# RoPE rotation reordered to multiply before the half swap, with engine schedules rearranged and two tail FFN steps moved from Pool to Vector

A Trainium2 kernel in raw Bass, reviewed for correctness before it was run.

## The reference

~~~python
import numpy as np
import jax
import jax.numpy as jnp
def _softmax(x, axis=-1):
    return jax.nn.softmax(x, axis=axis)
def _gelu(x):
    return jax.nn.gelu(x, approximate=True)
def _silu(x):
    return jax.nn.silu(x)
def _sigmoid(x):
    return jax.nn.sigmoid(x)
def _layernorm(x, axis=-1, eps=1e-05):
    m = jnp.mean(x, axis=axis, keepdims=True)
    v = jnp.var(x, axis=axis, keepdims=True)
    return (x - m) / jnp.sqrt(v + eps)
def _scatter_add(tgt, idx, src, axis=0):
    return tgt.at[idx].add(src)
def _segment_sum(src, seg, n):
    return jax.ops.segment_sum(src, seg, n)
kernel_name = 'mk_xattn_ffn_d1_seqx_r8_3e4707'
def setup_inputs(seed: int=0):
    np.random.seed(seed)
    _w = jnp.asarray
    def _rec_inputs():
        import jax
        import jax.numpy as jnp
        _rk = jax.random.key(seed)
        x = -0.0003929 + 0.9999 * jax.random.normal(jax.random.fold_in(_rk, 1), (32, 64, 512), jnp.float32)
        _lenS = 64 - jax.random.randint(jax.random.fold_in(_rk, 7), (32,), 0, max(1, 64 // 4) + 1, jnp.int32)
        _lenS2 = 64 - jax.random.randint(jax.random.fold_in(_rk, 8), (32,), 0, max(1, 64 // 4) + 1, jnp.int32)
        _ctx_4096P = jax.random.normal(jax.random.fold_in(_rk, 11), (32, 16, 512), jnp.float32)
        _ctx_4096c = jax.random.dirichlet(jax.random.fold_in(_rk, 511), 0.3 * jnp.ones((16,), jnp.float32), (32, 64))
        _ctx_4096t = jnp.einsum('bsk,bkd->bsd', _ctx_4096c, _ctx_4096P)
        _ctx_4096t = _ctx_4096t * jax.lax.rsqrt(jnp.mean(jnp.square(_ctx_4096t)) + 1e-12) * 0.953939
        ctx_4096 = 2.81802e-05 + 1.00001 * (_ctx_4096t + 0.3 * jax.random.normal(jax.random.fold_in(_rk, 611), (32, 64, 512), jnp.float32))
        pos_BxS2 = jnp.broadcast_to(jnp.arange(64, dtype=jnp.int32), (32, 64))
        _validS = jnp.arange(64)[None, :] < _lenS[:, None]
        _validS2 = jnp.arange(64)[None, :] < _lenS2[:, None]
        _causal = jnp.tril(jnp.ones((64, 64), dtype=bool))
        mask_BxSxS2_ik0 = jnp.where(jnp.broadcast_to(_validS2[:, None, :], (32, 64, 64)), 0, 1).astype(jnp.int32)
        return (x, ctx_4096, pos_BxS2, mask_BxSxS2_ik0)
    x, ctx_4096, pos_BxS2, mask_BxSxS2_ik0 = _rec_inputs()
    def _L0_xattn_setup():
        import jax, jax.numpy as jnp
        import numpy as np
        B, S, E = (2, 256, 512)
        H, KVH, D = (32, 8, 128)
        GROUPS = H // KVH
        MAX_POS = 512
        ROPE_THETA = 10000.0
        def _rope_tables(max_pos, dim, theta):
            inv_freq = 1.0 / theta ** (jnp.arange(0, dim, 2, dtype=jnp.float32) / dim)
            t = jnp.arange(max_pos, dtype=jnp.float32)
            freqs = jnp.einsum('i,j->ij', t, inv_freq)
            emb = jnp.concatenate([freqs, freqs], axis=-1)
            return (jnp.cos(emb), jnp.sin(emb))
        def _rotate_half(x):
            x1, x2 = (x[..., :x.shape[-1] // 2], x[..., x.shape[-1] // 2:])
            return jnp.concatenate([-x2, x1], axis=-1)
        key = jax.random.key(seed)
        ks = jax.random.split(key, 8)
        scale_w = 1.0 / np.sqrt(E)
        query = jax.random.normal(ks[0], (B, S, E), dtype=jnp.float32)
        k_in = jax.random.normal(ks[1], (B, S, E), dtype=jnp.float32)
        v_in = jax.random.normal(ks[2], (B, S, E), dtype=jnp.float32)
        position_ids = jnp.broadcast_to(jnp.arange(S, dtype=jnp.int64), (B, S))
        src_mask = jnp.tril(jnp.ones((S, S), dtype=jnp.int32))
        src_mask = jnp.broadcast_to(src_mask, (B, S, S))
        Wq = jax.random.normal(ks[3], (E, H * D), dtype=jnp.float32) * scale_w
        Wk = jax.random.normal(ks[4], (E, KVH * D), dtype=jnp.float32) * scale_w
        Wv = jax.random.normal(ks[5], (E, KVH * D), dtype=jnp.float32) * scale_w
        Wo = jax.random.normal(ks[6], (H * D, E), dtype=jnp.float32) * scale_w
        return {'query': query, 'key': k_in, 'value': v_in, 'position_ids': position_ids, 'src_mask': src_mask, 'Wq': Wq, 'Wk': Wk, 'Wv': Wv, 'Wo': Wo}
    _L0_xattn_all = _L0_xattn_setup()
    _L0_xattn_in = {k: v for k, v in _L0_xattn_all.items() if k in ('Wq', 'Wk', 'Wv', 'Wo')}
    del _L0_xattn_all
    def _L0_ffn_setup():
        import jax, jax.numpy as jnp
        import numpy as np
        @jax.custom_vjp
        def ste_sign(w):
            return jnp.sign(w)
        def _ste_fwd(w):
            return (jnp.sign(w), w)
        def _ste_bwd(w, g):
            mask = ((w > -1) & (w < 1)).astype(g.dtype)
            return (g * mask,)
        ste_sign.defvjp(_ste_fwd, _ste_bwd)
        key = jax.random.key(seed)
        k = jax.random.split(key, 6)
        B, S, H, O, E = (4, 256, 512, 512, 8)
        return {'x': jax.random.normal(k[0], (B, S, H), dtype=jnp.float32), 'weight': jax.random.normal(k[1], (O, H), dtype=jnp.float32) * 0.02, 'bias': jax.random.normal(k[2], (O,), dtype=jnp.float32) * 0.02, 'gate_w': jax.random.normal(k[3], (E, H), dtype=jnp.float32) * 0.02, 'in_channel_scale': jax.random.normal(k[4], (E, H), dtype=jnp.float32), 'out_channel_scale': jax.random.normal(k[5], (E, O), dtype=jnp.float32)}
    _L0_ffn_all = _L0_ffn_setup()
    _L0_ffn_in = {k: v for k, v in _L0_ffn_all.items() if k in ('weight', 'bias', 'gate_w', 'in_channel_scale', 'out_channel_scale')}
    del _L0_ffn_all
    return {'x': x, 'ctx_4096': ctx_4096, 'pos_BxS2': pos_BxS2, 'mask_BxSxS2_ik0': mask_BxSxS2_ik0, 'L0_xattn_Wq': _L0_xattn_in['Wq'], 'L0_xattn_Wk': _L0_xattn_in['Wk'], 'L0_xattn_Wv': _L0_xattn_in['Wv'], 'L0_xattn_Wo': _L0_xattn_in['Wo'], 'L0_ffn_weight': _L0_ffn_in['weight'], 'L0_ffn_bias': _L0_ffn_in['bias'], 'L0_ffn_gate_w': _L0_ffn_in['gate_w'], 'L0_ffn_in_channel_scale': _L0_ffn_in['in_channel_scale'], 'L0_ffn_out_channel_scale': _L0_ffn_in['out_channel_scale']}
def reference(x, ctx_4096, pos_BxS2, mask_BxSxS2_ik0, L0_xattn_Wq, L0_xattn_Wk, L0_xattn_Wv, L0_xattn_Wo, L0_ffn_weight, L0_ffn_bias, L0_ffn_gate_w, L0_ffn_in_channel_scale, L0_ffn_out_channel_scale):
    import jax
    import jax.numpy as jnp
    def _L0_xattn_ref(query, key, value, position_ids, src_mask, Wq, Wk, Wv, Wo):
        import jax, jax.numpy as jnp
        import numpy as np
        B, S, E = (2, 256, 512)
        H, KVH, D = (32, 8, 128)
        GROUPS = H // KVH
        MAX_POS = 512
        ROPE_THETA = 10000.0
        def _rope_tables(max_pos, dim, theta):
            inv_freq = 1.0 / theta ** (jnp.arange(0, dim, 2, dtype=jnp.float32) / dim)
            t = jnp.arange(max_pos, dtype=jnp.float32)
            freqs = jnp.einsum('i,j->ij', t, inv_freq)
            emb = jnp.concatenate([freqs, freqs], axis=-1)
            return (jnp.cos(emb), jnp.sin(emb))
        def _rotate_half(x):
            x1, x2 = (x[..., :x.shape[-1] // 2], x[..., x.shape[-1] // 2:])
            return jnp.concatenate([-x2, x1], axis=-1)
        nb, q_len, _ = query.shape
        q = (query @ Wq).reshape(nb, q_len, H, D).transpose(0, 2, 1, 3)
        k = (key @ Wk).reshape(nb, q_len, KVH, D).transpose(0, 2, 1, 3)
        v = (value @ Wv).reshape(nb, q_len, KVH, D).transpose(0, 2, 1, 3)
        cos_t, sin_t = _rope_tables(MAX_POS, D, ROPE_THETA)
        cos = cos_t[position_ids][:, None]
        sin = sin_t[position_ids][:, None]
        q = q * cos + _rotate_half(q) * sin
        k = k * cos + _rotate_half(k) * sin
        k = jnp.repeat(k, GROUPS, axis=1)
        v = jnp.repeat(v, GROUPS, axis=1)
        scores = jnp.einsum('bhqd,bhkd->bhqk', q, k) / jnp.sqrt(jnp.float32(D))
        mask = src_mask[:, None]
        scores = jnp.where(mask == 0, jnp.float32(-1000000000.0), scores)
        attn = jax.nn.softmax(scores, axis=-1)
        x = jnp.einsum('bhqk,bhkd->bhqd', attn, v)
        x = x.transpose(0, 2, 1, 3).reshape(nb, q_len, H * D)
        return x @ Wo
    def _L0_ffn_ref(x, weight, bias, gate_w, in_channel_scale, out_channel_scale):
        import jax, jax.numpy as jnp
        import numpy as np
        @jax.custom_vjp
        def ste_sign(w):
            return jnp.sign(w)
        def _ste_fwd(w):
            return (jnp.sign(w), w)
        def _ste_bwd(w, g):
            mask = ((w > -1) & (w < 1)).astype(g.dtype)
            return (g * mask,)
        ste_sign.defvjp(_ste_fwd, _ste_bwd)
        B, S, H = x.shape
        xf = x.reshape(-1, H)
        router_logits = xf @ gate_w.T
        routing = jax.nn.softmax(router_logits.astype(jnp.float32), axis=1).astype(x.dtype)
        in_scale = routing @ in_channel_scale
        out_scale = routing @ out_channel_scale
        wb = ste_sign(weight)
        out = xf * in_scale @ wb.T * out_scale + bias
        return out.reshape(B, S, -1)
    x = x + _L0_xattn_ref(_layernorm(x, axis=-1), ctx_4096, ctx_4096, pos_BxS2, mask_BxSxS2_ik0, L0_xattn_Wq, L0_xattn_Wk, L0_xattn_Wv, L0_xattn_Wo)
    x = x + _L0_ffn_ref(_layernorm(x, axis=-1), L0_ffn_weight, L0_ffn_bias, L0_ffn_gate_w, L0_ffn_in_channel_scale, L0_ffn_out_channel_scale)
    return x
_drawn_inputs = setup_inputs
def setup_inputs(seed=0):
    import zlib
    import numpy as np
    out = dict(_drawn_inputs(seed))
    spreads = {}
    factors = {'L0_ffn_bias': 8.0}
    for name, (base, spread) in spreads.items():
        noise = np.random.default_rng([zlib.crc32(name.encode()), seed]).standard_normal(out[name].shape)
        drawn = base * np.exp(spread * noise) if base else spread * noise
        out[name] = jnp.asarray(drawn.astype(out[name].dtype))
    for name, factor in factors.items():
        out[name] = (out[name] * factor).astype(out[name].dtype)
    return out
~~~

## The kernel before

This version passed the check below.

Parts that the change does not touch are left out, as marked.

~~~python
import concourse.bass as bass
from concourse import mybir
from contextlib import ExitStack
F32 = mybir.dt.float32
F32R = mybir.dt.float32r
I32 = mybir.dt.int32
ALU = mybir.AluOpType
ACT = mybir.ActivationFunctionType
AX = mybir.AxisListType
def attention_ffn(nc, x, ctx_in, pos, mask, wq, wk, wv, wo, ffn_w, ffn_bias, gate_w, in_scale, out_scale,
                  rope, out):
    B, S, E = x.shape
    D = 128
    H, KVH = wq.shape[1] // D, wk.shape[1] // D
    HG = H // KVH
    NE = gate_w.shape[0]
    MAXPOS = rope.shape[0]
    P = 128
    EC = E // P
    QT = 4
    TILES = B * S // P
    PAIRS = TILES // QT
    BT = PAIRS * P
    SLOTS = QT * KVH
    KQ = 1 + HG
    PROJ = KQ + 1
    CH = PROJ + HG
    RING = 5
    WRING = 3
    TJ = 2
    SCALE = float(D) ** -0.5
    MASKED = -1.0e9 / SCALE
    EPS = 1e-5
    STREAM = [0, 1, 2, 3, 6, 4, 7, 5, 8, 9]
    PLACE = [STREAM.index(c) for c in range(CH)]
# ... lines 36 to 44 left out
    with stack:
        def sb(name, shape, dt=F32):
            return stack.enter_context(nc.sbuf_tensor(name, shape, dt))
        def sem(name):
            return stack.enter_context(nc.semaphore(name))
# ... lines 50 to 56 left out
        qT = sb("qT", [P, HG // 2, 2 * BT])
        kT = sb("kT", [P, BT])
        vT = sb("vT", [P, BT])
        v_hi, v_lo = (sb(n, [P, PAIRS, D], F32R) for n in ("v_hi", "v_lo"))
        oT_hi, oT_lo = (sb(n, [P, PAIRS, HG, P], F32R) for n in ("oT_hi", "oT_lo"))
        scores = sb("scores", [P, PAIRS, 2 * P])
        msk = sb("msk", [P, PAIRS, P], I32)
        probs = sb("probs", [P, 2, 2, 2, S])
        pT_hi, pT_lo = (sb(n, [P, 2, 2 * P], F32R) for n in ("pT_hi", "pT_lo"))
        swp = sb("swp", [P, 2, BT])
        rot = sb("rot", [P, BT])
        ident = sb("ident", [P, P])
        smax = sb("smax", [P, 2, 4])
        ssum = sb("ssum", [P, 2, 4])
        srec = sb("srec", [P, 2, 4])
        c_tile, x_tile, f_tile, fT = (sb(n, [P, E]) for n in ("c_tile", "x_tile", "f_tile", "fT"))
        rows = sb("rows", [P, 2 * P])
        pos_i = sb("pos_i", [P, TILES], I32)
        pos_f, pos_w = sb("pos_f", [P, TILES]), sb("pos_w", [P, TILES])
        pos_one, pos_first = sb("pos_one", [P, 1], I32), sb("pos_first", [P, PAIRS], I32)
# ... lines 77 to 95 left out
        chunk = [stack.enter_context(nc.psum_tensor(f"chunk{i}", [P, 512], F32)) for i in range(3)]
        sc_ps, tr_ps, aux = (stack.enter_context(nc.psum_tensor(n, [P, 512], F32)) for n in ("sc_ps", "tr_ps", "aux"))
        o_ps = [stack.enter_context(nc.psum_tensor(f"o_ps{i}", [P, 512], F32)) for i in range(2)]
        C_BANK, X_BANK = [aux, sc_ps, tr_ps, o_ps[0]], [chunk[0], chunk[2], o_ps[1], aux]
        ROWS_BANK, SGN_BANK, GATE_BANK = [sc_ps, tr_ps], [sc_ps, tr_ps, o_ps[0], aux], o_ps[1]
        x_first = [x_tile, f_tile, fT, y]
        class FfnBuffers:
            def __init__(self, stat, mv, var, rstd, bank, tile, tile_T, route, routeT, rexp, rmax, rsum, rrec, xs_hi, xs_lo, y):
                self.stat, self.mv, self.var, self.rstd = stat, mv, var, rstd
                self.bank, self.tile, self.tile_T = bank, tile, tile_T
                self.route, self.routeT, self.rexp = route, routeT, rexp
                self.rmax, self.rsum, self.rrec = rmax, rsum, rrec
                self.xs_hi, self.xs_lo, self.y = xs_hi, xs_lo, y
        in_slot = FfnBuffers(f_stat[:, :], f_mv[:, :], f_var[:, :], f_rstd[:, :], aux[:, :], f_tile[:, :], fT[:, :], route[:, :], routeT[:, :], rexp[:, :],
                             rmax[:, :], rsum[:, :], rrec[:, :], xs_hi[:, :], xs_lo[:, :], y[:, :])
        at_end = [FfnBuffers(s_stat[:, p, :], s_mv[:, p, :], s_var[:, p:p + 1], s_rstd[:, p:p + 1],
                             [aux, sc_ps, tr_ps, o_ps[0]][p][:, :], raw[:, p, :], four_tiles[:, p, :],
                             swp[:, 0, bass.ts(p, P)], cT_hi[:, p, 0:P], rot[:, 32 * p:32 * p + NE],
                             rot[:, P + 4 * p:P + 4 * p + 1], rot[:, P + 4 * p + 1:P + 4 * p + 2],
                             rot[:, P + 4 * p + 2:P + 4 * p + 3],
                             xT_hi[:, p, 0:E], xT_lo[:, p, 0:E],
                             (cosT if p < 2 else sinT)[:, bass.ts(p % 2, E)]) for p in range(PAIRS)]
        OUT_BANK = [0, 1, 2, 0]
        PROJ_BANK = [1, 2, 0, 1, 2, 1]
        raw_in = [sem(f"raw_in{r}") for r in range(RING)]
        x_in, c_in, rows_in, mask_in, res_in = (sem(n) for n in ("x_in", "c_in", "rows_in", "mask_in", "res_in"))
        pos_in, gate_in, fw_in, sc_in, bias_in = (sem(n) for n in ("pos_in", "gate_in", "fw_in", "sc_in", "bias_in"))
        out_done = sem("out_done")
        c_first_in, x_first_in = ([sem(f"{n}{p}") for p in range(PAIRS)] for n in ("c_first_in", "x_first_in"))
        pos_first_ok, rows_first_in, route_ok = sem("pos_first_ok"), sem("rows_first_in"), sem("route_ok")
        waits_passed, ident_ok, zeros_ok, consts = (sem(n) for n in ("waits_passed", "ident_ok", "zeros_ok", "consts"))
        pos1, pos2, gate_tr, gate_ok = (sem(n) for n in ("pos1", "pos2", "gate_tr", "gate_ok"))
        fw_neg, fw_sgn, fw_tr, fw_ok, sc_hi, sc_lo = (sem(n) for n in ("fw_neg", "fw_sgn", "fw_tr", "fw_ok", "sc_hi", "sc_lo"))
        wsplit_hi, wsplit_lo = sem("wsplit_hi"), sem("wsplit_lo")
        proj_done, outproj_done = sem("proj_done"), sem("outproj_done")
        swapped, cos_done, sin_done, roped = sem("swapped"), sem("cos_done"), sem("sin_done"), sem("roped")
        vT_ok, v_tr, v_h, v_ok = sem("vT_ok"), sem("v_tr"), sem("v_h"), sem("v_ok")
        scores_done, masked, maxed, shifted = sem("scores_done"), sem("masked"), sem("maxed"), sem("shifted")
        exped, summed, recd, probs_ok = sem("exped"), sem("summed"), sem("recd"), sem("probs_ok")
        probs_tr, pT_h, pT_l = sem("probs_tr"), sem("pT_h"), sem("pT_l")
        pv_done, o_hi, o_lo, added, fill_ok = (sem(n) for n in ("pv_done", "o_hi", "o_lo", "added", "fill_ok"))
        pos_ok, rows_tr, rope_ok = sem("pos_ok"), sem("rows_tr"), sem("rope_ok")
        x_st1, x_st2, x_st3, x_st4, xn_ok = (sem(n) for n in ("x_st1", "x_st2", "x_st3", "x_st4", "xn_ok"))
        x_tr, x_hi, x_lo, c_tr, c_hi, c_lo = (sem(n) for n in ("x_tr", "x_hi", "x_lo", "c_tr", "c_hi", "c_lo"))
        f_st1, f_st2, f_st3, f_st4, fn_ok = (sem(n) for n in ("f_st1", "f_st2", "f_st3", "f_st4", "fn_ok"))
# ... lines 141 to 144 left out
        LAST_STEPS = 8
        block = stack.enter_context(nc.Block())
        class Slot:
            def __init__(self, q, g, ffn, intake, residual=False):
                self.q, self.g = q, g
                self.U = q * KVH + g
# ... lines 151 to 267 left out
        def _(pool):
# ... lines 269 to 306 left out
            def add_residual(f, place, b):
                wait_alone(pool, y_mul, f + 1)
                nc.gpsimd.tensor_tensor(b.y, b.y, row(acc, place), ALU.add).then_inc(y_ok, 1)
            def slot(s):
                t, f, residual = jobs_of(s)
# ... lines 312 to 324 left out
                if s.first_proj:
                    wait_alone(pool, rows_tr, PAIRS)
                    nc.gpsimd.memset(scores[:, :, :], MASKED).then_inc(fill_ok, 1)
                if s.ffn:
                    xs_lo_split(f[0], in_slot)
# ... lines 330 to 336 left out
                if s.new_mask:
                    wait_alone(pool, shifted, s.U * PAIRS)
                    nc.gpsimd.memset(scores[:, :, :], MASKED).then_inc(fill_ok, 1)
                if s.number == SLOTS:
                    for n in range(HG):
                        split_lo(s, n)
            def last_step(s, step, p):
                f, place, b = last_tile(p)
                if step == 0 and p == 0:
                    wait_alone(pool, roped, SLOTS * KQ)
                    nc.gpsimd.memset(swp[:, 0, :], 0.0).then_inc(route_ok, 1)
                if step == 0:
                    f_root(f, b)
                if step == 1:
                    add_bias(f, place)
                if step == 5:
                    xs_lo_split(f, b)
                if step == 6:
                    add_residual(f, place, b)
            run_slots(pool, slot, last_step)
        @block.scalar
        def _(act):
            def copy(dst, src):
                return nc.scalar.activation(dst, src, ACT.Copy)
            def split_hi(s, n):
                c = STREAM[n] if s.proj else PROJ + n
                r = n % RING
                act.wait_ge(raw_in[r], 16 * ((CH // RING) * s.U + n // RING + 1))
                if c < PROJ:
                    if not (s.first_proj and c < WRING):
                        act.wait_ge(proj_done, s.U * PROJ + c - WRING + 1)
                    hi = flat(w_hi[:, c % WRING, :, :])
                else:
                    if s.wo:
                        act.wait_ge(outproj_done, (s.U - 1) * PAIRS)
                    hi = wo_hi[:, c - PROJ, :]
                copy(hi, raw[:, r, :]).then_inc(wsplit_hi, 1)
            def v_in_rows(s):
                act.wait_ge(v_tr, s.U)
                if not s.first_attn:
                    act.wait_ge(pv_done, (s.U - 1) * PAIRS)
                copy(flat2(v_hi), tr_ps[:, :]).then_inc(v_h, 1)
            def exp_pair(s, p):
                act.wait_ge(shifted, (s.U - 1) * PAIRS + p + 1)
                e = probs[:, p % 2, :, :, :].rearrange("p a b t -> p (a b t)")
                nc.scalar.activation(e, e, ACT.Exp, scale=SCALE).then_inc(exped, 1)
            def pT_hi_split(s, p):
                n = (s.U - 1) * PAIRS + p
                act.wait_ge(probs_tr, n + 1)
                if not (s.first_attn and p == 0):
                    act.wait_ge(pv_done, n)
                copy(pT_hi[0:S, 0, :], tr_ps[0:S, 0:2 * P])
                copy(pT_hi[S:P, 1, :], tr_ps[S:P, 0:2 * P]).then_inc(pT_h, 1)
            def out_hi(s, p):
                act.wait_ge(pv_done, (s.U - 1) * PAIRS + p + 1)
                if not s.first_attn:
                    act.wait_ge(outproj_done, (s.U - 2) * PAIRS + p + 1)
                copy(oT_hi[:, p, :, :].rearrange("p h (b s) -> p b h s", b=2),
                     o_ps[p % 2][:, :].rearrange("p (b h s) -> p b h s", b=2, h=HG)).then_inc(o_hi, 1)
            def swap(s, j):
                bank = chunk[PROJ_BANK[j]]
                act.wait_ge(proj_done, s.U * PROJ + j + 1)
                if j >= 2:
                    act.wait_ge(roped, s.U * KQ + j - 1)
                elif not s.first_proj:
                    act.wait_ge(roped, s.U * KQ - j)
                b = swp[:, j % 2, :]
                copy(b[0:D // 2, :], bank[D // 2:D, :])
                copy(b[D // 2:D, :], bank[0:D // 2, :]).then_inc(swapped, 1)
            def v_out(s):
                act.wait_ge(proj_done, (s.U + 1) * PROJ)
                if s.first_proj:
                    act.wait_ge(sc_lo, 2)
                else:
                    act.wait_ge(v_tr, s.U)
                copy(vT[:, :], chunk[PROJ_BANK[PROJ - 1]][:, :]).then_inc(vT_ok, 1)
            def c_split(t, place):
                act.wait_ge(c_tr, t + 1)
                copy(cT_hi[:, :, span(place * P, P)], by_chunk(aux)).then_inc(c_hi, 1)
            def rope_tables(t, place):
                act.wait_ge(rows_tr, t + 1)
                copy(cosT[:, span(place * P, P)], aux[:, 0:P])
                copy(sinT[:, span(place * P, P)], aux[:, P:2 * P]).then_inc(rope_ok, 1)
            def x_split(t, place):
                act.wait_ge(x_tr, t + 1)
                copy(xT_hi[:, :, span(place * P, P)], by_chunk(aux)).then_inc(x_hi, 1)
            def f_transposed(f, b):
                act.wait_ge(fn_tr, f + 1)
                copy(b.tile_T, b.bank).then_inc(fn_T, 1)
            def router_exp(f, b):
                act.wait_ge(rm_ok, f + 1)
                nc.scalar.activation(b.rexp, b.bank[:, 0:NE], ACT.Exp, bias=b.rmax, accum_out=b.rsum).then_inc(re_ok, 1)
            def route_hi(f, b):
                act.wait_ge(rt_tr, f + 1)
                copy(b.routeT, b.bank[:, 0:P]).then_inc(rt_hi, 1)
            def xs_split(f, b):
                act.wait_ge(xs_ok, f + 1)
                copy(b.xs_hi, b.tile_T).then_inc(xs_h, 1)
            def out_scales(f, b):
                act.wait_ge(osc_done, f + 1)
                if b is in_slot:
                    act.wait_ge(out_done, 16 * (f + 1))
                copy(b.y, b.bank).then_inc(osc_ok, 1)
            def store(f, b):
                act.wait_ge(y_ok, f + 1)
                nc.scalar.dma_start(row_of(out_t, f), b.y).then_inc(out_done, 16)
            def load_residual(t, place):
                nc.scalar.dma_start(row(acc, place), row_of(x_t, t)).then_inc(res_in, 16)
            def slot(s):
                t, f, residual = jobs_of(s)
# ... lines 447 to 472 left out
                if s.ffn:
                    router_exp(f[0], in_slot)
                if s.attn:
                    out_hi(s, 0)
                if s.number == SLOTS:
                    for n in range(HG):
                        split_hi(s, n)
                if s.attn:
                    pT_hi_split(s, 2)
                if s.proj:
                    swap(s, 0)
                if s.attn:
                    out_hi(s, 1)
                if s.proj:
                    split_hi(s, 3)
                    split_hi(s, 4)
                if s.attn:
                    pT_hi_split(s, 3)
                if s.proj:
                    swap(s, 1)
                if s.ffn:
                    route_hi(f[0], in_slot)
                if s.attn:
                    out_hi(s, 2)
                if s.proj:
                    split_hi(s, 5)
                    split_hi(s, 6)
                    swap(s, 2)
                if s.attn:
                    out_hi(s, 3)
                if s.proj:
                    split_hi(s, 7)
                if s.first_proj:
                    ffn_constants()
                if s.ffn:
                    xs_split(f[0], in_slot)
                    out_scales(f[0], in_slot)
                if s.proj:
                    swap(s, 3)
                    split_hi(s, 8)
                    split_hi(s, 9)
# ... lines 514 to 518 left out
                if s.residual:
                    load_residual(*residual)
            def last_step(s, step, p):
                f, _, b = last_tile(p)
                piece = [None, f_transposed, router_exp, route_hi, xs_split, out_scales, None, store][step]
                if piece:
                    piece(f, b)
            def ffn_constants():
                act.wait_ge(gate_tr, 1)
                copy(gateT[:, :, :], by_chunk(GATE_BANK)[:, :, 0:NE]).then_inc(gate_ok, 1)
                act.wait_ge(sc_in, 16 * 6)
                copy(in_sc[:, :], in_raw[:, :]).then_inc(sc_hi, 1)
                copy(out_sc[:, :], out_raw).then_inc(sc_hi, 1)
                for c in range(EC):
                    act.wait_ge(fw_tr, c + 1)
                    copy(sgnT[:, c, :], SGN_BANK[c][:, :]).then_inc(fw_ok, 1)
            def first_quarter():
                for p in range(PAIRS):
                    act.wait_ge(c_tr, p + 1)
                    copy(cT_hi[:, :, bass.ts(p, P)], by_chunk(C_BANK[p])).then_inc(c_hi, 1)
                split_hi(first_slot, 0)
                for p in range(PAIRS):
                    act.wait_ge(x_tr, p + 1)
                    copy(xT_hi[:, :, bass.ts(p, P)], by_chunk(X_BANK[p])).then_inc(x_hi, 1)
                split_hi(first_slot, 1)
                for i in range(PAIRS // 2):
# ... lines 545 to 555 left out
        def _(dve):
# ... lines 557 to 581 left out
            def soft_b(s, p):
                n = (s.U - 1) * PAIRS + p
                e = probs[:, p % 2, :, :, :].rearrange("p a b t -> p (a b) t")
                dve.wait_ge(exped, n + 1)
                nc.vector.tensor_reduce(ssum[:, p % 2, :], e, AX.X, ALU.add).then_inc(summed, 1)
                dve.wait_ge(summed, n + 1)
                nc.vector.reciprocal(srec[:, p % 2, :], ssum[:, p % 2, :]).then_inc(recd, 1)
                dve.wait_ge(recd, n + 1)
                nc.vector.tensor_tensor(e, e, srec[:, p % 2, :].unsqueeze(2).to_broadcast([P, 4, S]),
                                        ALU.mult).then_inc(probs_ok, 1)
            def v_lo_split(s):
                dve.wait_ge(v_h, s.U)
                lo_of(flat2(v_lo), tr_ps[:, :],
                      flat2(v_hi)).then_inc(v_ok, 1)
            def pT_lo_split(s, p):
                dve.wait_ge(pT_h, (s.U - 1) * PAIRS + p + 1)
                lo_of(pT_lo[0:S, 0, :], tr_ps[0:S, 0:2 * P], pT_hi[0:S, 0, :])
                lo_of(pT_lo[S:P, 1, :], tr_ps[S:P, 0:2 * P], pT_hi[S:P, 1, :]).then_inc(pT_l, 1)
            def out_lo(s, p):
                dve.wait_ge(o_hi, (s.U - 1) * PAIRS + p + 1)
                lo_of(oT_lo[:, p, :, :].rearrange("p h (b s) -> p b h s", b=2),
                      o_ps[p % 2][:, :].rearrange("p (b h s) -> p b h s", b=2, h=HG),
                      oT_hi[:, p, :, :].rearrange("p h (b s) -> p b h s", b=2)).then_inc(o_lo, 1)
            def rotate(s, j):
                n = s.U * KQ + j
                k = j % 2
                here = span(s.side * BT, BT)
                if s.first_proj and j == 0:
                    dve.wait_ge(fw_sgn, EC)
                else:
                    dve.wait_ge(roped, n)
                dve.wait_ge(swapped, n + 1)
                nc.vector.tensor_tensor(rot[:, :], chunk[PROJ_BANK[j]][:, :], cosT[:, here], ALU.mult).then_inc(cos_done, 1)
                nc.vector.tensor_tensor(swp[:, k, :], swp[:, k, :], sinT[:, here], ALU.mult).then_inc(sin_done, 1)
                if s.attn and j == 0:
                    dve.wait_ge(scores_done, s.U * PAIRS)
                dve.wait_ge(cos_done, n + 1)
                dve.wait_ge(sin_done, n + 1)
                if j == 0:
                    dst, a, b = kT[:, :], rot[:, :], swp[:, k, :]
                else:
                    h = j - 1
                    dst = qT[:, h // 2, :].rearrange("p (b a s) -> p b a s", a=2, s=S)[:, :, h % 2, :]
                    a = rot[:, :].rearrange("p (b s) -> p b s", s=S)
                    b = swp[:, k, :].rearrange("p (b s) -> p b s", s=S)
                nc.vector.tensor_tensor(dst, a, b, ALU.add).then_inc(roped, 1)
            def pick_positions(t):
                dve.wait_ge(rows_tr, t)
                nc.vector.tensor_scalar(pos_one[:, :], pos_f[:, one(t)], 0.0, float(MAXPOS - 1), ALU.max, ALU.min).then_inc(pos_ok, 1)
            def tile_stats(src, stat, mv, var, st1, st2, st3, n):
                nc.vector.bn_stats(stat, src).then_inc(st1, 1)
                wait_alone(dve, st1, n + 1)
                nc.vector.bn_aggr(mv, stat).then_inc(st2, 1)
                dve.wait_ge(st2, n + 1)
                nc.vector.tensor_scalar(var, mv[:, 1:2], EPS, None, ALU.add).then_inc(st3, 1)
            def x_stats(t):
                dve.wait_ge(x_in, 16 * (t - PAIRS + 1))
                tile_stats(x_tile[:, :], x_stat[:, :], x_mv[:, :], x_var[:, :], x_st1, x_st2, x_st3, t)
            def x_norm(t):
                dve.wait_ge(x_st4, t + 1)
                nc.vector.tensor_scalar(x_tile[:, :], x_tile[:, :], x_mv[:, 0:1], x_rstd[:, :],
                                        ALU.subtract, ALU.mult).then_inc(xn_ok, 1)
            def c_lo_split(t, place):
                dve.wait_ge(c_hi, t + 1)
                lo_of(cT_lo[:, :, span(place * P, P)], by_chunk(aux), cT_hi[:, :, span(place * P, P)]).then_inc(c_lo, 1)
            def x_lo_split(t, place):
                dve.wait_ge(x_hi, t + 1)
                lo_of(xT_lo[:, :, span(place * P, P)], by_chunk(aux), xT_hi[:, :, span(place * P, P)]).then_inc(x_lo, 1)
            def f_stats(f, place, b):
                tile_stats(row(acc, place), b.stat, b.mv, b.var, f_st1, f_st2, f_st3, f)
            def f_norm(f, place, b):
                dve.wait_ge(f_st4, f + 1)
                nc.vector.tensor_scalar(b.tile, row(acc, place), b.mv[:, 0:1], b.rstd,
                                        ALU.subtract, ALU.mult).then_inc(fn_ok, 1)
            def router_max(f, b):
                dve.wait_ge(lg_done, f + 1)
                nc.vector.tensor_reduce(b.rmax, b.bank[:, 0:NE], AX.X, ALU.max, negate=True).then_inc(rm_ok, 1)
            def routing(f, b):
                dve.wait_ge(re_ok, f + 1)
# ... lines 661 to 675 left out
            def slot(s):
# ... lines 677 to 716 left out
                    soft_b(s, 3)
                if s.ffn:
                    routing(f[0], in_slot)
                if s.attn:
                    out_lo(s, 0)
                    pT_lo_split(s, 2)
                if s.first_proj:
                    ffn_constants()
                if s.proj:
                    rotate(s, 0)
                if s.attn:
                    out_lo(s, 1)
                    pT_lo_split(s, 3)
                if s.proj:
                    rotate(s, 1)
                if s.ffn:
                    route_lo(f[0], in_slot)
                if s.attn:
                    out_lo(s, 2)
                if s.ffn:
                    scale_in(f[0], in_slot)
                if s.proj:
                    rotate(s, 2)
                if s.first_proj:
                    scales_lo()
                if s.attn:
                    out_lo(s, 3)
                if s.proj:
                    rotate(s, 3)
                if s.ffn:
                    finish(f[0], in_slot)
                if s.proj:
                    rotate(s, 4)
                if isinstance(s.g, int) and s.g == 1 and s.proj and s.number != 1:
                    wait_alone(dve, res_in, 16 * PAIRS * s.q)
            def last_step(s, step, p):
                f, place, b = last_tile(p)
                if step == 0:
                    add_out(s, p)
                    dve.wait_ge(added, (s.U - 2) * PAIRS + p + 1)
                    f_stats(f, place, b)
                    if p == 0:
                        dve.wait_ge(route_ok, 1)
                    f_norm(f, place, b)
                if step == 2:
                    router_max(f, b)
                    routing(f, b)
                if step == 3:
                    route_lo(f, b)
                if step == 4:
                    scale_in(f, b)
                if step == 6:
                    finish(f, b)
            def first_positions():
                dve.wait_ge(pos_in, 16)
                nc.vector.tensor_copy(pos_f[:, :], pos_i[:, :]).then_inc(pos1, 1)
                dve.wait_ge(pos1, 1)
                nc.vector.tensor_scalar(pos_w[:, :], pos_f[:, :], 0.0, float(MAXPOS), ALU.is_lt, ALU.mult).then_inc(pos2, 1)
                dve.wait_ge(pos2, 1)
                nc.vector.tensor_tensor(pos_f[:, :], pos_f[:, :], pos_w[:, :], ALU.add).then_inc(pos1, 1)
                dve.wait_ge(pos1, 2)
                nc.vector.tensor_scalar(pos_first[:, :], pos_f[:, 0:PAIRS], 0.0, float(MAXPOS - 1),
                                        ALU.max, ALU.min).then_inc(pos_first_ok, 1)
                dve.sem_inc(pos_ok, PAIRS)
            def first_quarter():
                for p in range(PAIRS):
                    dve.wait_ge(x_first_in[p], 16)
                    nc.vector.bn_stats(s_stat[:, p, :], acc[:, p, :]).then_inc(x_st1, 1)
                    dve.wait_ge(c_hi, p + 1)
                    here = bass.ts(p, P)
                    lo_of(cT_lo[:, :, here], by_chunk(C_BANK[p]), cT_hi[:, :, here]).then_inc(c_lo, 1)
                for p in range(PAIRS):
                    dve.wait_ge(x_st1, p + 1)
                    nc.vector.bn_aggr(s_mv[:, p, :], s_stat[:, p, :]).then_inc(x_st2, 1)
                dve.wait_ge(x_st2, PAIRS)
                nc.vector.tensor_scalar(s_var[:, :].unsqueeze(2), s_mv[:, :, 1:2], EPS, None, ALU.add).then_inc(x_st3, PAIRS)
                dve.wait_ge(x_st4, PAIRS)
                for p in range(PAIRS):
                    nc.vector.tensor_scalar(x_first[p][:, :], acc[:, p, :], s_mv[:, p, 0:1], s_rstd[:, p:p + 1],
                                            ALU.subtract, ALU.mult).then_inc(xn_ok, 1)
                for p in range(PAIRS):
                    dve.wait_ge(x_hi, p + 1)
                    here = bass.ts(p, P)
                    lo_of(xT_lo[:, :, here], by_chunk(X_BANK[p]), xT_hi[:, :, here]).then_inc(x_lo, 1)
            def ffn_constants():
                dve.wait_ge(fw_in, 16)
                for c in range(EC):
                    if c > 0:
                        dve.wait_ge(fw_sgn, c)
                    nc.vector.tensor_scalar(rot[:, :], fw[:, c, :], 0.0, None, ALU.is_lt).then_inc(fw_neg, 1)
                    dve.wait_ge(fw_neg, c + 1)
                    nc.vector.scalar_tensor_tensor(fw[:, c, :], fw[:, c, :], 0.0, rot[:, :],
                                                   ALU.is_gt, ALU.subtract).then_inc(fw_sgn, 1)
            def scales_lo():
                dve.wait_ge(sc_hi, 2)
                lo_of(in_sc[32:64, :], in_raw[32:64, :], in_sc[32:64, :]).then_inc(sc_lo, 1)
                lo_of(out_sc[32:64, :], out_raw[32:64, :], out_sc[32:64, :]).then_inc(sc_lo, 1)
            first_positions()
            first_quarter()
            run_slots(dve, slot, last_step)
        @block.tensor
        def _(pe):
            def transpose(dst, src):
                return nc.tensor.transpose(dst, src, ident[:, :])
            def transpose_tile(bank, src):
# ... lines 822 to 829 left out
                    last = nc.tensor.matmul(bank, a_lo, b_hi, start=False, stop=i == n - 1)
                return last
            def out_proj(s, p):
                n = (s.U - 2) * PAIRS + p
                if p == 3:
                    pe.wait_ge(added, n - 2)
                elif s.after_last:
                    pe.wait_ge(added, (s.U - 3) * PAIRS + (4 if p == 0 else p + 1))
                elif p == 0:
                    pe.wait_ge(cos_done, (s.U - 1) * KQ + 3)
                elif p == 1:
                    pe.wait_ge(vT_ok, s.U)
                else:
                    pe.wait_ge(cos_done, (s.U - 1) * KQ + 5)
                if p == 0:
                    pe.wait_ge(wsplit_lo, SLOTS * CH + HG if s.after_last else s.U * CH)
                pe.wait_ge(o_lo, n + 1)
                split_products(chunk[OUT_BANK[p]][:, :],
                               [(oT_hi[:, p, h, :], oT_lo[:, p, h, :], wo_hi[:, h, :], wo_lo[:, h, :])
                                for h in range(HG)]).then_inc(outproj_done, 1)
            def v_rows(s):
                pe.wait_ge(vT_ok, s.U)
                if not s.first_attn:
# ... lines 853 to 856 left out
            def scores_of(s, p):
                n = (s.U - 1) * PAIRS + p
                pe.wait_ge(roped, s.U * KQ)
                if not (s.first_attn and p == 0):
                    pe.wait_ge(masked, n)
# ... lines 862 to 882 left out
                split_products(o_ps[p % 2][:, :], [(v_hi[:, p, :], v_lo[:, p, :], flat2(pT_hi), flat2(pT_lo))]).then_inc(pv_done, 1)
            def project(s, j):
                if s.first_proj and j < 2:
                    pe.wait_ge(c_lo if j == 0 else x_lo, PAIRS)
                if j < 3 and s.wo:
                    pe.wait_ge(added, (s.U - 2) * PAIRS + 2 + j)
                elif j == 0 and not s.first_proj:
                    pe.wait_ge(vT_ok, s.U)
                elif j == 1 and not s.first_proj:
                    pe.wait_ge(cos_done, s.U * KQ)
                elif j == 2 and not s.first_proj:
                    pe.wait_ge(cos_done, (s.U - 1) * KQ + 3)
                elif j >= 3:
                    pe.wait_ge(cos_done, s.U * KQ + [1, 2, 4][j - 3])
                pe.wait_ge(wsplit_lo, s.U * CH + PLACE[j] + 1)
                src_hi, src_lo = (xT_hi, xT_lo) if 0 < j < PROJ - 1 else (cT_hi, cT_lo)
                here = span(s.side * BT, BT)
                split_products(chunk[PROJ_BANK[j]][:, :],
                               [(w_hi[:, j % WRING, c, :], w_lo[:, j % WRING, c, :], src_hi[:, c, here], src_lo[:, c, here])
                                for c in range(EC)]).then_inc(proj_done, 1)
            def t_context(t):
                pe.wait_ge(c_in, 16 * (t - PAIRS + 1))
                transpose_tile(aux, c_tile).then_inc(c_tr, 1)
# ... lines 906 to 917 left out
            def t_logits(f, b):
# ... lines 919 to 922 left out
                last.then_inc(lg_done, 1)
            def t_route(f, b):
                pe.wait_ge(rt_ok, f + 1)
                transpose(b.bank[:, 0:P], b.route).then_inc(rt_tr, 1)
# ... lines 927 to 943 left out
            def slot(s):
# ... lines 945 to 977 left out
                if s.ffn:
                    t_logits(f, in_slot)
                if s.proj:
                    project(s, 0)
                if s.attn:
                    probs_T(s, 2)
                    values(s, 1)
                if s.proj:
                    project(s, 1)
                if s.attn:
                    probs_T(s, 3)
                    values(s, 2)
                if s.ffn:
                    t_route(f, in_slot)
                if s.proj:
                    project(s, 2)
                if s.first_proj:
                    ffn_constants()
                if s.ffn:
                    t_in_scales(f, in_slot)
                if s.attn:
                    values(s, 3)
                if s.proj:
# ... lines 1001 to 1007 left out
                if s.proj:
                    project(s, 5)
            def last_step(s, step, p):
                f, _, b = last_tile(p)
                if step == 0:
# ... lines 1013 to 1015 left out
            def first_quarter():
# ... lines 1017 to 1026 left out
                for p in range(PAIRS):
# ... lines 1028 to 1030 left out
                    transpose(bank[:, bass.ts(i, P)], rows_first[:, p, 0:P])
                    transpose(bank[:, bass.ts(2 + i, P)], rows_first[:, p, P:2 * P]).then_inc(rows_tr, 1)
            def ffn_constants():
                pe.wait_ge(x_lo, PAIRS)
# ... lines 1035 to 1042 left out
            first_quarter()
            run_slots(pe, slot, last_step)
_INS = ["x", "ctx_4096", "pos_BxS2", "mask_BxSxS2_ik0", "L0_xattn_Wq", "L0_xattn_Wk", "L0_xattn_Wv", "L0_xattn_Wo",
        "L0_ffn_weight", "L0_ffn_bias", "L0_ffn_gate_w", "L0_ffn_in_channel_scale", "L0_ffn_out_channel_scale"]
def rope_table(positions=512, dim=128, theta=10000.0):
    import numpy as np
    inv = (1.0 / np.float32(theta) ** (np.arange(0, dim, 2, dtype=np.float32) / np.float32(dim))).astype(np.float32)
    angle = np.arange(positions, dtype=np.float32)[:, None] * inv[None, :]
    c, s = np.cos(angle), np.sin(angle)
    return np.concatenate([c, c, -s, s], axis=1).astype(np.float32)
def kernel(**inputs):
    import numpy as np
    import concourse.bacc as bacc
    from concourse.bass_utils import run_bass_kernel_spmd as run
    nc = bacc.Bacc("TRN2", target_bir_lowering=False, num_devices=1)
    arrays = {f"in_{n}": np.ascontiguousarray(inputs[n]) for n in _INS}
    arrays["rope_table"] = rope_table()
    args = [nc.dram_tensor(n, a.shape, mybir.dt.from_np(a.dtype), kind="ExternalInput").ap() for n, a in arrays.items()]
    shape = arrays["in_x"].shape
    args.append(nc.dram_tensor("result", shape, F32, kind="ExternalOutput").ap())
# ... lines 1063 to 1066 left out
~~~

## The change

The rotation now has the Vector engine multiply the projected chunk by cos and by a sign-flipped sin straight out of PSUM. The Scalar engine then swaps the halves of the sin product in SBUF, and Vector adds the two. The PSUM bank is therefore released by one `multiplied` semaphore, without waiting for a Scalar read of the bank. Slot orders on the Scalar, Vector and Tensor engines are rearranged to put other work between multiply and add, and the last tiles' `xs_lo` split and residual add move from Pool to Vector.

~~~diff
--- before.py
+++ after.py
@@ -62,10 +62,10 @@
         scores = sb("scores", [P, PAIRS, 2 * P])
         msk = sb("msk", [P, PAIRS, P], I32)
         probs = sb("probs", [P, 2, 2, 2, S])
         pT_hi, pT_lo = (sb(n, [P, 2, 2 * P], F32R) for n in ("pT_hi", "pT_lo"))
-        swp = sb("swp", [P, 2, BT])
-        rot = sb("rot", [P, BT])
+        rot, tmp = sb("rot", [P, BT]), sb("tmp", [P, BT])
+        swp = sb("swp", [P, BT])
         ident = sb("ident", [P, P])
         smax = sb("smax", [P, 2, 4])
         ssum = sb("ssum", [P, 2, 4])
         srec = sb("srec", [P, 2, 4])
@@ -109,9 +109,9 @@
         in_slot = FfnBuffers(f_stat[:, :], f_mv[:, :], f_var[:, :], f_rstd[:, :], aux[:, :], f_tile[:, :], fT[:, :], route[:, :], routeT[:, :], rexp[:, :],
                              rmax[:, :], rsum[:, :], rrec[:, :], xs_hi[:, :], xs_lo[:, :], y[:, :])
         at_end = [FfnBuffers(s_stat[:, p, :], s_mv[:, p, :], s_var[:, p:p + 1], s_rstd[:, p:p + 1],
                              [aux, sc_ps, tr_ps, o_ps[0]][p][:, :], raw[:, p, :], four_tiles[:, p, :],
-                             swp[:, 0, bass.ts(p, P)], cT_hi[:, p, 0:P], rot[:, 32 * p:32 * p + NE],
+                             swp[:, bass.ts(p, P)], cT_hi[:, p, 0:P], rot[:, 32 * p:32 * p + NE],
                              rot[:, P + 4 * p:P + 4 * p + 1], rot[:, P + 4 * p + 1:P + 4 * p + 2],
                              rot[:, P + 4 * p + 2:P + 4 * p + 3],
                              xT_hi[:, p, 0:E], xT_lo[:, p, 0:E],
                              (cosT if p < 2 else sinT)[:, bass.ts(p % 2, E)]) for p in range(PAIRS)]
@@ -127,9 +127,9 @@
         pos1, pos2, gate_tr, gate_ok = (sem(n) for n in ("pos1", "pos2", "gate_tr", "gate_ok"))
         fw_neg, fw_sgn, fw_tr, fw_ok, sc_hi, sc_lo = (sem(n) for n in ("fw_neg", "fw_sgn", "fw_tr", "fw_ok", "sc_hi", "sc_lo"))
         wsplit_hi, wsplit_lo = sem("wsplit_hi"), sem("wsplit_lo")
         proj_done, outproj_done = sem("proj_done"), sem("outproj_done")
-        swapped, cos_done, sin_done, roped = sem("swapped"), sem("cos_done"), sem("sin_done"), sem("roped")
+        multiplied, swapped, roped = sem("multiplied"), sem("swapped"), sem("roped")
         vT_ok, v_tr, v_h, v_ok = sem("vT_ok"), sem("v_tr"), sem("v_h"), sem("v_ok")
         scores_done, masked, maxed, shifted = sem("scores_done"), sem("masked"), sem("maxed"), sem("shifted")
         exped, summed, recd, probs_ok = sem("exped"), sem("summed"), sem("recd"), sem("probs_ok")
         probs_tr, pT_h, pT_l = sem("probs_tr"), sem("pT_h"), sem("pT_l")
@@ -343,17 +343,13 @@
             def last_step(s, step, p):
                 f, place, b = last_tile(p)
                 if step == 0 and p == 0:
                     wait_alone(pool, roped, SLOTS * KQ)
-                    nc.gpsimd.memset(swp[:, 0, :], 0.0).then_inc(route_ok, 1)
+                    nc.gpsimd.memset(swp[:, :], 0.0).then_inc(route_ok, 1)
                 if step == 0:
                     f_root(f, b)
                 if step == 1:
                     add_bias(f, place)
-                if step == 5:
-                    xs_lo_split(f, b)
-                if step == 6:
-                    add_residual(f, place, b)
             run_slots(pool, slot, last_step)
         @block.scalar
         def _(act):
             def copy(dst, src):
@@ -393,17 +389,11 @@
                     act.wait_ge(outproj_done, (s.U - 2) * PAIRS + p + 1)
                 copy(oT_hi[:, p, :, :].rearrange("p h (b s) -> p b h s", b=2),
                      o_ps[p % 2][:, :].rearrange("p (b h s) -> p b h s", b=2, h=HG)).then_inc(o_hi, 1)
             def swap(s, j):
-                bank = chunk[PROJ_BANK[j]]
-                act.wait_ge(proj_done, s.U * PROJ + j + 1)
-                if j >= 2:
-                    act.wait_ge(roped, s.U * KQ + j - 1)
-                elif not s.first_proj:
-                    act.wait_ge(roped, s.U * KQ - j)
-                b = swp[:, j % 2, :]
-                copy(b[0:D // 2, :], bank[D // 2:D, :])
-                copy(b[D // 2:D, :], bank[0:D // 2, :]).then_inc(swapped, 1)
+                act.wait_ge(multiplied, s.U * KQ + j + 1)
+                copy(swp[0:D // 2, :], tmp[D // 2:D, :])
+                copy(swp[D // 2:D, :], tmp[0:D // 2, :]).then_inc(swapped, 1)
             def v_out(s):
                 act.wait_ge(proj_done, (s.U + 1) * PROJ)
                 if s.first_proj:
                     act.wait_ge(sc_lo, 2)
@@ -478,30 +468,26 @@
                     for n in range(HG):
                         split_hi(s, n)
                 if s.attn:
                     pT_hi_split(s, 2)
+                    out_hi(s, 1)
                 if s.proj:
                     swap(s, 0)
-                if s.attn:
-                    out_hi(s, 1)
-                if s.proj:
                     split_hi(s, 3)
                     split_hi(s, 4)
+                if s.ffn:
+                    route_hi(f[0], in_slot)
                 if s.attn:
                     pT_hi_split(s, 3)
+                    out_hi(s, 2)
                 if s.proj:
                     swap(s, 1)
-                if s.ffn:
-                    route_hi(f[0], in_slot)
-                if s.attn:
-                    out_hi(s, 2)
-                if s.proj:
                     split_hi(s, 5)
                     split_hi(s, 6)
+                if s.attn:
+                    out_hi(s, 3)
+                if s.proj:
                     swap(s, 2)
-                if s.attn:
-                    out_hi(s, 3)
-                if s.proj:
                     split_hi(s, 7)
                 if s.first_proj:
                     ffn_constants()
                 if s.ffn:
@@ -601,30 +587,30 @@
                 dve.wait_ge(o_hi, (s.U - 1) * PAIRS + p + 1)
                 lo_of(oT_lo[:, p, :, :].rearrange("p h (b s) -> p b h s", b=2),
                       o_ps[p % 2][:, :].rearrange("p (b h s) -> p b h s", b=2, h=HG),
                       oT_hi[:, p, :, :].rearrange("p h (b s) -> p b h s", b=2)).then_inc(o_lo, 1)
-            def rotate(s, j):
+            def multiply(s, j):
                 n = s.U * KQ + j
-                k = j % 2
                 here = span(s.side * BT, BT)
                 if s.first_proj and j == 0:
                     dve.wait_ge(fw_sgn, EC)
                 else:
                     dve.wait_ge(roped, n)
-                dve.wait_ge(swapped, n + 1)
-                nc.vector.tensor_tensor(rot[:, :], chunk[PROJ_BANK[j]][:, :], cosT[:, here], ALU.mult).then_inc(cos_done, 1)
-                nc.vector.tensor_tensor(swp[:, k, :], swp[:, k, :], sinT[:, here], ALU.mult).then_inc(sin_done, 1)
+                dve.wait_ge(proj_done, s.U * PROJ + j + 1)
+                nc.vector.tensor_tensor(rot[:, :], chunk[PROJ_BANK[j]][:, :], cosT[:, here], ALU.mult)
+                nc.vector.tensor_tensor(tmp[:, :], chunk[PROJ_BANK[j]][:, :], sinT[:, here], ALU.mult).then_inc(multiplied, 1)
+            def rope_add(s, j):
+                n = s.U * KQ + j
                 if s.attn and j == 0:
                     dve.wait_ge(scores_done, s.U * PAIRS)
-                dve.wait_ge(cos_done, n + 1)
-                dve.wait_ge(sin_done, n + 1)
+                dve.wait_ge(swapped, n + 1)
                 if j == 0:
-                    dst, a, b = kT[:, :], rot[:, :], swp[:, k, :]
+                    dst, a, b = kT[:, :], rot[:, :], swp[:, :]
                 else:
                     h = j - 1
                     dst = qT[:, h // 2, :].rearrange("p (b a s) -> p b a s", a=2, s=S)[:, :, h % 2, :]
                     a = rot[:, :].rearrange("p (b s) -> p b s", s=S)
-                    b = swp[:, k, :].rearrange("p (b s) -> p b s", s=S)
+                    b = swp[:, :].rearrange("p (b s) -> p b s", s=S)
                 nc.vector.tensor_tensor(dst, a, b, ALU.add).then_inc(roped, 1)
             def pick_positions(t):
                 dve.wait_ge(rows_tr, t)
                 nc.vector.tensor_scalar(pos_one[:, :], pos_f[:, one(t)], 0.0, float(MAXPOS - 1), ALU.max, ALU.min).then_inc(pos_ok, 1)
@@ -722,32 +708,40 @@
                     pT_lo_split(s, 2)
                 if s.first_proj:
                     ffn_constants()
                 if s.proj:
-                    rotate(s, 0)
+                    multiply(s, 0)
                 if s.attn:
                     out_lo(s, 1)
+                if s.ffn:
+                    route_lo(f[0], in_slot)
+                if s.proj:
+                    rope_add(s, 0)
+                if s.attn:
                     pT_lo_split(s, 3)
                 if s.proj:
-                    rotate(s, 1)
-                if s.ffn:
-                    route_lo(f[0], in_slot)
+                    multiply(s, 1)
                 if s.attn:
                     out_lo(s, 2)
+                if s.proj:
+                    rope_add(s, 1)
+                    multiply(s, 2)
                 if s.ffn:
                     scale_in(f[0], in_slot)
-                if s.proj:
-                    rotate(s, 2)
+                if s.attn:
+                    out_lo(s, 3)
+                if s.proj:
+                    rope_add(s, 2)
                 if s.first_proj:
                     scales_lo()
-                if s.attn:
-                    out_lo(s, 3)
-                if s.proj:
-                    rotate(s, 3)
+                if s.proj:
+                    multiply(s, 3)
+                    rope_add(s, 3)
+                    multiply(s, 4)
                 if s.ffn:
                     finish(f[0], in_slot)
                 if s.proj:
-                    rotate(s, 4)
+                    rope_add(s, 4)
                 if isinstance(s.g, int) and s.g == 1 and s.proj and s.number != 1:
                     wait_alone(dve, res_in, 16 * PAIRS * s.q)
             def last_step(s, step, p):
                 f, place, b = last_tile(p)
@@ -764,10 +758,16 @@
                 if step == 3:
                     route_lo(f, b)
                 if step == 4:
                     scale_in(f, b)
+                if step == 5:
+                    dve.wait_ge(xs_h, f + 1)
+                    lo_of(b.xs_lo, b.tile_T, b.xs_hi).then_inc(xs_l, 1)
                 if step == 6:
                     finish(f, b)
+                    dve.wait_ge(y_mul, f + 1)
+                    dve.wait_ge(biased, f + 1)
+                    nc.vector.tensor_tensor(b.y, b.y, row(acc, place), ALU.add).then_inc(y_ok, 1)
             def first_positions():
                 dve.wait_ge(pos_in, 16)
                 nc.vector.tensor_copy(pos_f[:, :], pos_i[:, :]).then_inc(pos1, 1)
                 dve.wait_ge(pos1, 1)
@@ -835,13 +835,13 @@
                     pe.wait_ge(added, n - 2)
                 elif s.after_last:
                     pe.wait_ge(added, (s.U - 3) * PAIRS + (4 if p == 0 else p + 1))
                 elif p == 0:
-                    pe.wait_ge(cos_done, (s.U - 1) * KQ + 3)
+                    pe.wait_ge(multiplied, (s.U - 1) * KQ + 3)
                 elif p == 1:
                     pe.wait_ge(vT_ok, s.U)
                 else:
-                    pe.wait_ge(cos_done, (s.U - 1) * KQ + 5)
+                    pe.wait_ge(multiplied, (s.U - 1) * KQ + 5)
                 if p == 0:
                     pe.wait_ge(wsplit_lo, SLOTS * CH + HG if s.after_last else s.U * CH)
                 pe.wait_ge(o_lo, n + 1)
                 split_products(chunk[OUT_BANK[p]][:, :],
@@ -888,13 +888,13 @@
                     pe.wait_ge(added, (s.U - 2) * PAIRS + 2 + j)
                 elif j == 0 and not s.first_proj:
                     pe.wait_ge(vT_ok, s.U)
                 elif j == 1 and not s.first_proj:
-                    pe.wait_ge(cos_done, s.U * KQ)
+                    pe.wait_ge(multiplied, s.U * KQ)
                 elif j == 2 and not s.first_proj:
-                    pe.wait_ge(cos_done, (s.U - 1) * KQ + 3)
+                    pe.wait_ge(multiplied, (s.U - 1) * KQ + 3)
                 elif j >= 3:
-                    pe.wait_ge(cos_done, s.U * KQ + [1, 2, 4][j - 3])
+                    pe.wait_ge(multiplied, s.U * KQ + [1, 2, 4][j - 3])
                 pe.wait_ge(wsplit_lo, s.U * CH + PLACE[j] + 1)
                 src_hi, src_lo = (xT_hi, xT_lo) if 0 < j < PROJ - 1 else (cT_hi, cT_lo)
                 here = span(s.side * BT, BT)
                 split_products(chunk[PROJ_BANK[j]][:, :],
@@ -983,13 +983,13 @@
                     probs_T(s, 2)
                     values(s, 1)
                 if s.proj:
                     project(s, 1)
+                if s.ffn:
+                    t_route(f, in_slot)
                 if s.attn:
                     probs_T(s, 3)
                     values(s, 2)
-                if s.ffn:
-                    t_route(f, in_slot)
                 if s.proj:
                     project(s, 2)
                 if s.first_proj:
                     ffn_constants()
@@ -1048,9 +1048,9 @@
     import numpy as np
     inv = (1.0 / np.float32(theta) ** (np.arange(0, dim, 2, dtype=np.float32) / np.float32(dim))).astype(np.float32)
     angle = np.arange(positions, dtype=np.float32)[:, None] * inv[None, :]
     c, s = np.cos(angle), np.sin(angle)
-    return np.concatenate([c, c, -s, s], axis=1).astype(np.float32)
+    return np.concatenate([c, c, s, -s], axis=1).astype(np.float32)
 def kernel(**inputs):
     import numpy as np
     import concourse.bacc as bacc
     from concourse.bass_utils import run_bass_kernel_spmd as run
~~~

## The check

The check is the build for the chip, then a run in the instruction-level simulator with its race detector on. The run must end, and the outputs must be finite and agree with the reference within bounds. The ways it can end:

A. it passes
B. a data race: two accesses to the same memory (SBUF, PSUM or DRAM) that nothing orders, a PSUM bank conflict among them
C. a semaphore race: a wait that different increments can meet, or an increment or clear that is not ordered with a wait and can change what the wait sees
D. deadlock or hang: instructions wait on each other for ever, whether the build finds the cycle, the simulator stops, or the run times out
E. NaN or inf turns up in an output or on the way
F. wrong values: finite, but they differ from the reference by more than the check allows
G. a read of memory that was never written or still holds another tile's data, or an access out of bounds
H. the build refuses the kernel: no space, an operand or instruction that the hardware rules do not allow, or a check of the builder such as low-precision accumulation
I. the chip stops the program with an error

## The review, before the run

Sizes: HG=4, KQ=5, PROJ=6, CH=10, PAIRS=4, SLOTS=32.

**Arithmetic.** Swapping after the multiply needs the sin table to be [s, -s]. Then `swp[0:64] = tmp[64:128]` gives -s·x2 and `swp[64:128] = tmp[0:64]` gives s·x1. This is correct.

**`rot`, `tmp`, `swp`.**
- `multiply` n waits `roped >= n`. That covers `rope_add` n-1, which itself waited `swapped >= n`, so both `rot` and `tmp` are free.
- `swap` n waits `multiplied >= n+1`, which follows that `roped` wait, so `swp` is no longer being read.
- The first product carries no increment. The second, on the same engine, does; the passing code already relies on this for `pT_hi` and `pT_lo`.
- In the tail, Pool clears `swp` only after `roped` reaches 160.

**PSUM banks.** Only Vector now reads the K/Q chunks. `PROJ_BANK` is [1,2,0,1,2,1]. Projects 3, 4 and 5 wait `multiplied` at +1, +2 and +4, which are the last readers of banks 1, 2 and 1. The out-projection waits at +3 and +5 match banks 0 and 2. The Trainium skill's PSUM page makes a same-bank, same-quadrant overlap of two engines an error; none is visible here.

**Deadlock.**
- In a full slot, `out_hi(1)` precedes `swap(0)`, and `multiply(0)` precedes `out_lo(1)`.
- `t_route`, `route_hi` and `route_lo` all move ahead of the p=3 probabilities together.
- `multiply(4)` now precedes `finish`. It needs project 4, hence `wsplit_lo` +6, hence `split_hi(5)`, which is early on Scalar.
- No cycle is found in the visible code. Pool's middle lines are hidden.

**Tail.** `lo_of(b.xs_lo, b.tile_T, b.xs_hi)` has the right operand order and waits `xs_h`. The residual add waits `y_mul` and `biased`. `xs_l` and `y_ok` now have two incrementing engines, but Vector's count for f=12 should come only after the consumers of f=11 have passed. `biased` is declared and incremented in hidden lines.

**`cosT` and `sinT` (least trust).** Scalar writes them and Vector reads them.
- The old `rotate` waited `swapped, n + 1` before its multiplies. That Scalar increment follows the table copies in Scalar's program order, so it also ordered the tables.
- `multiply` drops that wait. In the first slot at j=0 it has only `dve.wait_ge(fw_sgn, EC)`, which is Vector's own semaphore, and `dve.wait_ge(proj_done, s.U * PROJ + j + 1)`, which is `proj_done >= 1`.
- Project 0 in that slot waits `c_lo >= 4` and `wsplit_lo >= 1`. The latter reaches back only to Scalar's `split_hi(first_slot, 0)`.
- Scalar's `first_quarter` order is four `c_hi` copies, `split_hi(0)`, four `x_hi` copies, `split_hi(1)`, then the loop `for i in range(PAIRS // 2)`. By its two trips and `ROWS_BANK`, that loop is the table evacuation.
- Vector's latest visible knowledge of Scalar is `x_hi >= 4`, which is still before that loop.
- `rows_tr` would only show that the transposes were done, not the copies into `cosT` and `sinT`. No visible Vector line waits `rope_ok`.
- Tensor probably waits `rope_ok` when it reuses `sc_ps` and `tr_ps` in `ffn_constants`, but that comes after project 2, too late for project 0.
- An earlier `rope_ok` wait through a first-slot intake looks unlikely. `ffn_constants` reuses `aux` after waiting `x_lo >= PAIRS`, which would not cover a fifth tile.

So the first `multiply` reads `cosT` and `sinT` with nothing ordering it after Scalar's writes. Vector's eight sign operations may hide this in time, but they give no ordering. From j=1 on, `rope_add(0)` has waited `swapped`. Later quarters inherit order from earlier `swapped` waits, and probably from `aux` reuse. Only the first trip is exposed. If timing also fails, the read would return unwritten memory.

**Build.** SBUF total is unchanged (2·512 words becomes 512+512). The partition-64-to-0 copies on Scalar keep their old form, with an SBUF source.

Chances: A 17%, B 68%, C 2%, D 4%, E 2%, F 1%, G 4%, H 2%, I 0%.

Forecast: B

## The result

The version failed with a data race.

~~~text
RaceCondition: Single-core race (core 0)
READ(cosT) without proper synchronization with prior op WRITE(cosT) which is Activation instruction #15, but this READ is only synchronized with Activation instructions through #13.
Prior Instruction I-1636 : ACT Activation wait:S[rows_tr]>=2 out=[dt.float32@cosT_set:[[1024, 128], [1, 256]]] in=[dt.float32@sc_ps_set:[[512, 128], [1, 256]], 0, 1, 0] func=ActivationFunctionType.Copy 
Current Instruction I-3530 : DVE TensorTensor wait:S[proj_done]>=1 out=[dt.float32@rot_set:[[512, 128], [1, 512]]] in=[dt.float32@chunk1_set:[[512, 128], [1, 512]], dt.float32@cosT_set:[[1024, 128], [1, 512]]] op=AluOpType.mult 
~~~

## The repair

A later version passed the same check. Against the failing version:

~~~diff
--- before.py
+++ after.py
@@ -587,18 +587,19 @@
                 dve.wait_ge(o_hi, (s.U - 1) * PAIRS + p + 1)
                 lo_of(oT_lo[:, p, :, :].rearrange("p h (b s) -> p b h s", b=2),
                       o_ps[p % 2][:, :].rearrange("p (b h s) -> p b h s", b=2, h=HG),
                       oT_hi[:, p, :, :].rearrange("p h (b s) -> p b h s", b=2)).then_inc(o_lo, 1)
             def multiply(s, j):
                 n = s.U * KQ + j
                 here = span(s.side * BT, BT)
                 if s.first_proj and j == 0:
                     dve.wait_ge(fw_sgn, EC)
+                    dve.wait_ge(rope_ok, PAIRS)
                 else:
                     dve.wait_ge(roped, n)
                 dve.wait_ge(proj_done, s.U * PROJ + j + 1)
                 nc.vector.tensor_tensor(rot[:, :], chunk[PROJ_BANK[j]][:, :], cosT[:, here], ALU.mult)
                 nc.vector.tensor_tensor(tmp[:, :], chunk[PROJ_BANK[j]][:, :], sinT[:, here], ALU.mult).then_inc(multiplied, 1)
             def rope_add(s, j):
                 n = s.U * KQ + j
                 if s.attn and j == 0:
                     dve.wait_ge(scores_done, s.U * PAIRS)
~~~

## Why

The fault is a wait that the old `rotate` held and the new `multiply` lacks. `rotate` had `dve.wait_ge(swapped, n + 1)` ahead of its cos and sin products. In that version the Scalar engine swapped the raw projection first, so `swapped` was needed for the data. It also ordered the RoPE tables, because Scalar writes `cosT` and `sinT` in `first_quarter`, earlier in its program than any `swap`.

After the change the swap follows the products, so `dve.wait_ge(swapped, n + 1)` moves into `rope_add`. `multiply` reads `cosT[:, here]` and `sinT[:, here]` before it. In the first slot at j=0 two waits remain:

- `dve.wait_ge(fw_sgn, EC)` is raised by Vector's own sign operations and carries nothing from Scalar.
- `dve.wait_ge(proj_done, s.U * PROJ + j + 1)` is `proj_done >= 1`. Project 0 rests on `c_lo >= 4`, which is Vector's own, and on the first weight split, which reaches Scalar only at `split_hi(first_slot, 0)`.

The tool's two numbers fit Scalar's visible order. That order is four `c_hi` copies, `split_hi(first_slot, 0)`, four `x_hi` copies, `split_hi(first_slot, 1)`, then `for i in range(PAIRS // 2):`. Vector waited `x_hi` up to 4 in its own `first_quarter`, so its newest visible knowledge of Scalar is the fourth `x_hi` copy. One instruction, the second weight split, lies between that copy and the first table copy. The message says the read is ordered through #13 and the write is #15, which is the same distance. Matching #13 to the fourth `x_hi` copy is an inference, since the loop body and possible earlier Scalar instructions are left out.

The write named waits `rows_tr >= 2` and reads `sc_ps`, the first entry of `ROWS_BANK`. It is therefore the first trip of the loop. It writes 256 columns of `cosT`, and the flagged product reads 512 from it. The read's `wait:S[proj_done]>=1` gives U=0 and j=0.

By the same reading of the order, the first `sinT` product and the tables of the second trip are unordered too. The message names only the first pair, so this was not run separately.

The repair is one line in the first-slot branch: `dve.wait_ge(rope_ok, PAIRS)`. In the visible `rope_tables`, `rope_ok` is raised on the `sinT` copy, after the `cosT` copy in Scalar's order, and a later version with this line passed. How the first quarter brings the count to 4 is in omitted lines. If those lines raise `rope_ok` as `rope_tables` does, it cures the fault and does not merely quiet the detector: Vector now waits for completion of the writes it reads.

One line suffices. For j=1 and later, `multiply` waits `roped`, which follows a `rope_add` that had waited `swapped`, so Scalar's first-quarter tables are behind it. The later quarters needed no new wait in the passing run, although the exact chain passes through omitted slot lines.

The sign change in `rope_table`, the split of `swp` into `tmp` and `swp`, the renamed PSUM waits on Tensor and the tail work moved from Pool to Vector are untouched by the repair. They have no part in this failure.

The message names the write as the prior instruction and the read as the current one, so in the simulated run the read did not come before that write. The message speaks of missing synchronization and gives no times.

## On a chip

It could do harm: the Trainium skill's architecture page says engines run in parallel and synchronise only through semaphores, so if Vector reached the first product before Scalar finished the tables, K of the first projection would be built from unwritten or stale SBUF. Whether real timing would ever let Vector get there first is not shown; project 0 and Vector's sign operations may usually hide the gap.

## The review in hindsight

The forecast was right: it named the buffer and the trip that the tool then reported, and the lost wait behind them, which the tool does not name. The deciding step was asking what else `swapped, n + 1` had ordered besides the swapped data, and finding the table copies earlier in Scalar's program. The review then bounded Vector's knowledge of Scalar at `x_hi >= 4`, one weight split before the table loop, which agrees with the tool's #13 against #15.

It also limited the exposure to the first trip, and a repair that adds a wait only there passed. The remark that Tensor probably waits `rope_ok` when it reuses the banks rested on omitted lines and stays unsettled, but nothing in the forecast depended on it.

## What to carry to other kernels

When a wait is moved later or removed, list everything the waiting engine reads or writes after it, not just the buffer the semaphore is named for; a wait on the completion of a compute engine's late instruction may also be what orders that engine's earlier writes. Do not count on this for an increment carried by a nop or by a DMA that the engine issued. Check the first trip separately, because later trips can inherit order from waits the first trip has not yet passed. For tables first written in a prologue, check that the first reader on each engine has a wait that covers the writer's last copy.
